# A change to a kernel

A Trainium2 kernel in raw Bass. Each change is traced through the code before it is run; then its result is given, and at the end why.

## The inputs

From the reference program:

~~~python
kernel_name = 'mk_vit_tower_d1_tok_img1024_r4_5d6909'
~~~

The reference program's inputs, by name, type and shape:

~~~text
x: float32 [16, 3, 96, 96]
L0_tok_W: float32 [768, 256]
L0_tok_b: float32 [256]
L0_tok_class_token: float32 [1, 1, 256]
L0_tok_pos_emb: float32 [1, 37, 256]
L0_attn_w_qkv: float32 [256, 768]
L0_attn_w_o: float32 [256, 256]
L0_ffn_w_queries: float32 [256, 256]
L0_ffn_keys: float32 [4, 128, 2, 32]
L0_ffn_down_embed: float32 [4096, 256]
L0_ffn_up_embed: float32 [4096, 256]
L0_ffn_w_gate: float32 [512, 256]
L0_ffn_w_up: float32 [512, 256]
L0_ffn_w_down: float32 [256, 512]
~~~

## The kernel

This version passes the check below. Parts that the changes do not touch are left out, as marked.

~~~python
import concourse.bass as bass
from concourse import mybir
from contextlib import ExitStack
F32 = mybir.dt.float32
F16 = mybir.dt.float16
F32R = mybir.dt.float32r
BF16 = mybir.dt.bfloat16
U32 = mybir.dt.uint32
ALU = mybir.AluOpType
ACT = mybir.ActivationFunctionType
AX = mybir.AxisListType
B, CIN, IMG, PATCH = 16, 3, 96, 16
SIDE = IMG // PATCH
D = 256
S = SIDE * SIDE + 1
T = B * S
KC_TOK = CIN * PATCH * PATCH // 128
DC = D // 128
H, DK = 16, 16
HP = 128 // DK
PER = 111 // S
GROUPS = [(b, min(PER, B - b)) for b in range(0, B, PER)]
ROWS = PER * S
PAIRS = H // 2
FH, NK, FN, TOPK = 4, 128, 32, 8
SLOTS = FH * TOPK
E = 4096
EX = E // NK
INTER = 512
IC = INTER // 128
Q = 4
TQ = T // Q
TQP = 160
TT = 32
TILES = TQP // TT
TP = Q * TQP
BANK = 512
HALF = T // 2
ACT_HEADS = (1, 4, 7)
SEGS = [4, 4, 6, 6, 12]
ROUND = 8
RING = 4
EPS = 1e-5
WSCALE = float(2 ** 14)
NEG = -1e30
C_ID = 0
C_COS = C_ID + 128
C_SIN = C_COS + S
C_CAUSAL = C_SIN + S
C_HEAD = C_CAUSAL + S
C_PAR = C_HEAD + HP
C_IOTA = C_PAR + 2 * DK
C_ALL = C_IOTA + 128
def valid(j):
    return min(TT, TQ - j * TT)
def vit_tower(nc, x, w_tok, b_tok, cls_tok, pos, w_qkv, w_o, w_queries, keys, down_e, up_e,
              w_gate, w_up, w_down, consts, out):
    ctx = ExitStack()
    with ctx:
        def sb(name, shape, dt=F32):
            return ctx.enter_context(nc.sbuf_tensor(name, shape, dt))
        def sem(name):
            return ctx.enter_context(nc.semaphore(name))
        con = sb("con", [128, C_ALL])
        ident = con[:, C_ID:C_ID + 128]
# ... lines 66 to 71 left out
        A = late[:, 0:slot_a_words].bitcast(F16).rearrange("p (i a q x t) -> p i a q x t", i=RING, a=2, q=Q, x=EX)
        w_at = [0]
        def late_part(*dims):
            width = dims[0] * dims[1]
            w_at[0] += width
            return late[:, w_at[0] - width:w_at[0]].rearrange("p (a b) -> p a b", a=dims[0])
# ... lines 78 to 93 left out
        big = sb("big", [128, EX * T])
        sil = big[:, :].rearrange("p (e t) -> p e t", e=EX)
        at = 0
        def part(width):
            nonlocal at
            at += width
            assert at <= EX * T
            return big[:, at - width:at]
# ... lines 102 to 108 left out
        slots = sb("slots", [128, slot_words])
        slots_h = slots[:, :].bitcast(F16)
        R = slots_h[:, 0:RING * ROUND * 128].rearrange("p (i y t) -> p i y t", i=RING, y=128)
        nat = slots[:, 0:14 * D].rearrange("p (a n) -> p a n", n=D)
        wq_nat, gate_nat, up_nat = nat[:, 0:2, :], nat[:, 2:6, :], nat[:, 6:10, :]
        down_nat = slots[:, 10 * D:14 * D].rearrange("p (a n) -> p a n", a=2)
        hn_nat = slots[:, 0:DC * T].rearrange("p (k t) -> p k t", k=DC)
        ue_flat = ue[:, :, :].rearrange("p e n -> p (e n)")
        qpad = ue_flat[:, 0:2 * B * ROWS].rearrange("p (a b r) -> p a b r", a=2, b=B)
        vblk = ue_flat[:, 2 * B * ROWS:2 * B * ROWS + B * D].rearrange("p (b c) -> p b c", b=B)
        x_re = ue_flat[:, 2 * B * ROWS:2 * B * ROWS + CIN * PATCH * IMG].rearrange(
            "p (c w n) -> p c w n", c=CIN, w=SIDE)
        xnT = actT[:, :, :].rearrange("p c t -> p (c t)")[:, 0:DC * T].rearrange("p (k t) -> p k t", k=DC)
        wqkv = part(DC * 3 * D).rearrange("p (k n) -> p k n", k=DC)
        wsw = part(DC * 2 * D).rearrange("p (k n) -> p k n", k=DC)
        wo = part(DC * D).rearrange("p (k n) -> p k n", k=DC)
        posful = part(D)
        addend = part(D)
        h = part(len(GROUPS) * D).rearrange("p (g n) -> p g n", n=D)
        keys_nat = part(FH * 2 * FN).rearrange("p (a h n) -> p a h n", h=FH, a=2)
        pr = part(2 * H * S).rearrange("p (g h s) -> p g h s", g=2, h=H)
        pT = part(2 * PAIRS * ROWS).rearrange("p (g c r) -> p g c r", g=2, c=PAIRS)
        vT = big[:, at - 2 * (H * S + PAIRS * ROWS):at - 2 * (H * S + PAIRS * ROWS) + 2 * DC * T].rearrange(
            "p (k b two s) -> p k b two s", k=DC, b=B, two=2)
        oT = part(2 * 2 * ROWS).rearrange("p (g a r) -> p g a r", g=2, a=2)
        xn = sb("xn", [128, 2, D])
        stats = sb("stats", [128, 6])
        mv = sb("mv", [128, 2])
        rs = sb("rs", [128, 4])
        red = sb("red", [128, 3, H])
# ... lines 139 to 157 left out
        rot = qT[:, :, 0:T]
        kT = sg[:, :]
        ps = ctx.enter_context(nc.psum_tensor("ps", [128, 8, 512], F32))
        def flat(bank, width):
            return ps[:, bank:bank + 2, :].rearrange("p a c -> p (a c)")[:, 0:width]
        h_dram = nc.dram_tensor("h_scratch", (T, D), F32, kind="Internal").ap()
        ld_con, ld_wtok, ld_pos, ld_bias = sem("ld_con"), sem("ld_wtok"), sem("ld_pos"), sem("ld_bias")
        ld_x = [sem(f"ld_x{c}") for c in range(CIN)]
        ld_qkv, ld_wo, ld_nat, ld_ue = sem("ld_qkv"), sem("ld_wo"), sem("ld_nat"), sem("ld_ue")
        ld_de = [sem("ld_de0"), sem("ld_de1")]
        ld_res, st_h = sem("ld_res"), sem("st_h")
        st_out = [sem("st_out0"), sem("st_out1")]
        dve_chain, act_chain, pool_chain = sem("dve_chain"), sem("act_chain"), sem("pool_chain")
        s_const, s_zero = sem("s_const"), sem("s_zero")
        pe_nat, act_nat, re_dve, re_act = sem("pe_nat"), sem("act_nat"), sem("re_dve"), sem("re_act")
        pe_patch, patch_dve, patch_act = sem("pe_patch"), sem("patch_dve"), sem("patch_act")
        pe_emb, xn_ready, pe_xn, xnT_ready = sem("pe_emb"), sem("xn_ready"), sem("pe_xn"), sem("xnT_ready")
        sw_ready, pe_qk, rope_done, kT_ready, kexp_dve, kexp_act = (
            sem("sw_ready"), sem("pe_qk"), sem("rope_done"), sem("kT_ready"), sem("kexp_dve"), sem("kexp_act"))
        pe_vT, vT_ready, pe_v, v_ready = sem("pe_vT"), sem("vT_ready"), sem("pe_v"), sem("v_ready")
        pe_sc, sc_sub, exp_done, prob_ready = sem("pe_sc"), sem("sc_sub"), sem("exp_done"), sem("prob_ready")
        pe_pT, pT_ready, pe_o, oT_ready, pe_wo = (
            sem("pe_pT"), sem("pT_ready"), sem("pe_o"), sem("oT_ready"), sem("pe_wo"))
        hn_ready, pe_hn, hn_nat_ready, hnT_ready, h_ready = (
            sem("hn_ready"), sem("pe_hn"), sem("hn_nat_ready"), sem("hnT_ready"), sem("h_ready"))
# ... lines 183 to 185 left out
        split_ready, hn_hi_ready, hn_lo_ready = sem("split_ready"), sem("hn_hi_ready"), sem("hn_lo_ready")
        pe_deT, deT_ready, pe_s, sil_ready = sem("pe_deT"), sem("deT_ready"), sem("pe_s"), sem("sil_ready")
        lg_ready, lg_exp, slots_ready = sem("lg_ready"), sem("lg_exp"), sem("slots_ready")
        pe_p, g_ready, pe_out, fin_ready = sem("pe_p"), sem("g_ready"), sem("pe_out"), sem("fin_ready")
        NG = len(GROUPS)
        NG_BANKS = 6
        def load_pixels(queue, c):
            queue.dma_start(x_sb[0:SIDE * B, c].rearrange("p a w -> p (a w)"),
                            x[:, c, :, :].rearrange("b (r a) w -> r b (a w)", r=SIDE)).then_inc(ld_x[c], 16)
        block = ctx.enter_context(nc.Block())
        @block.sync
        def _(sp):
            for c in (0, 2):
                load_pixels(sp, c)
            sp.dma_start(posful[0:ROWS, :], pos[0:1, :, :].broadcast_to([PER, S, D])).then_inc(ld_pos, 16)
            sp.dma_start(addend[0:ROWS, :], b_tok.rearrange("(a n) -> a n", a=1).broadcast_to([ROWS, D])
                         ).then_inc(ld_bias, 16)
            sp.wait_ge(ld_bias, 16)
            sp.dma_start(addend[0:ROWS:S, :], cls_tok[0, :, :].broadcast_to([PER, D])).then_inc(ld_pos, 16)
            sp.dma_start(wqkv[:, :, :], w_qkv.rearrange("(k p) n -> p k n", p=128)).then_inc(ld_qkv, 16)
            sp.dma_start(wq_nat, w_queries.rearrange("(a p) n -> p a n", p=128)).then_inc(ld_nat, 16)
            sp.dma_start(gate_nat, w_gate.rearrange("(a p) n -> p a n", p=128)).then_inc(ld_nat, 16)
            sp.dma_start(up_nat, w_up.rearrange("(a p) n -> p a n", p=128)).then_inc(ld_nat, 16)
            sp.dma_start(down_nat, w_down.rearrange("(a p) n -> p a n", p=128)).then_inc(ld_nat, 16)
            for p in range(2):
                sp.dma_start(keys_nat[:, p], keys[:, :, p, :].rearrange("h k n -> k h n")).then_inc(ld_nat, 16)
            sp.dma_start(wo[:, :, :], w_o.rearrange("(k p) n -> p k n", p=128)).then_inc(ld_wo, 16)
            for gi, (b0, n) in enumerate(GROUPS):
                sp.wait_ge(h_ready, gi + 1)
                sp.dma_start(h_dram[b0 * S:(b0 + n) * S, :], h[0:n * S, gi, :]).then_inc(st_h, 16)
            sp.wait_ge(pe_wo, NG)
            up_v = up_e.rearrange("(e p) n -> p e n", p=128)
            for c in range(4):
                w = EX // 4
                sp.dma_start(ue[:, c * w:(c + 1) * w, :], up_v[:, c * w:(c + 1) * w, :]).then_inc(ld_ue, 16)
            sp.wait_ge(st_h, 16 * NG)
            sp.wait_ge(pe_s, EX)
            for j in range(TILES):
                v = valid(j)
                for g in range(Q):
                    t0 = g * TQ + j * TT
                    sp.dma_start(resid[g * v:(g + 1) * v, j, :], h_dram[t0:t0 + v, :]).then_inc(ld_res, 16)
            for j in range(TILES):
                v = valid(j)
                sp.wait_ge(fin_ready, j + 1)
                for g in range(Q):
                    t0 = g * TQ + j * TT
                    sp.dma_start(out[t0:t0 + v, :], fin[g * v:(g + 1) * v, j % 2, :]).then_inc(st_out[j % 2], 16)
            for i in range(2):
                sp.wait_ge(st_out[i], 16 * Q * len(range(i, TILES, 2)))
        @block.gpsimd
        def _(pool):
            nc.gpsimd.memset(patchT.rearrange("p k (b s) -> p k b s", s=S)[:, :, :, 0:1], 0.0).then_inc(s_zero, 1)
            nc.gpsimd.memset(qpad, 0.0).then_inc(s_zero, 1)
            nc.gpsimd.memset(keysBD[:, :, :, :], 0.0).then_inc(s_zero, 1)
            nc.gpsimd.memset(hnT[:, :, 4 * 128:TP], 0.0).then_inc(s_zero, 1)
            pool.wait_ge(ld_qkv, 16)
            for k in range(DC):
                pair = wqkv[:, k, 0:2 * D].rearrange("p (c two) -> p c two", two=2)
                twin = wsw[:, k, :].rearrange("p (c two) -> p c two", two=2)
                nc.gpsimd.tensor_scalar(twin[:, :, 0], pair[:, :, 1], -1.0, None, ALU.mult).then_inc(sw_ready, 1)
                nc.gpsimd.tensor_copy(twin[:, :, 1], pair[:, :, 0]).then_inc(sw_ready, 1)
            for e2 in range(EX // 2 + 1):
                if e2 < EX // 2:
                    if e2 >= 2:
                        pool.wait_ge(split_ready, 2 * (e2 - 1))
                    pool.dma_start(de[:, e2 % 2, :, :],
                                   down_e[e2 * 256:(e2 + 1) * 256, :].rearrange("(a p) n -> p a n", p=128)
                                   ).then_inc(ld_de[e2 % 2], 16)
                if e2 == EX // 2 - 1:
                    pool.wait_ge(pe_sim, 2 * TILES)
                    pool.wait_ge(pe_gu, IC)
                    nc.gpsimd.memset(late[:, 0:slot_a_words], 0.0).then_inc(s_zero, 1)
                if e2 >= 1:
                    i = e2 - 1
                    pool.wait_ge(ld_de[i % 2], 16 * (i // 2 + 1))
                    if i >= 2:
                        pool.wait_ge(pe_deT, 2 * (i - 1))
                    nc.gpsimd.tensor_copy(de_hi[:, i % 2], de[:, i % 2]).then_inc(split_ready, 1)
                    pool.wait_ge(split_ready, 2 * i + 1)
                    nc.gpsimd.tensor_tensor(de_lo[:, i % 2], de[:, i % 2], de_hi[:, i % 2].bitcast(F32),
                                            ALU.subtract).then_inc(split_ready, 1)
        @block.scalar
        def _(act):
            act.dma_start(con[:, :], consts[:, :]).then_inc(ld_con, 16)
            load_pixels(act, 1)
            act.dma_start(wtok[:, :, :], w_tok.rearrange("(k p) n -> p k n", p=128)).then_inc(ld_wtok, 16)
            act.wait_ge(ld_con, 16)
            nc.scalar.copy(ident_h[:, :], ident).then_inc(s_const, 1)
            nc.scalar.copy(ident_r[:, :], ident).then_inc(s_const, 1)
            nc.scalar.copy(causal_h[:, :], con[:, C_CAUSAL:C_CAUSAL + S]).then_inc(s_const, 1)
            act.wait_ge(ld_x[CIN - 1], 16)
            for w in range(SIDE):
                nc.scalar.copy(x_re[0:SIDE * B, CIN - 1, w, :].rearrange("p (r n) -> p r n", r=PATCH),
                               x_sb[0:SIDE * B, CIN - 1, :, w * PATCH:(w + 1) * PATCH]).then_inc(re_act, 1)
            act.wait_ge(s_zero, 1)
            for u in range(1, 2 * KC_TOK, 2):
                act.wait_ge(pe_patch, u + 1)
                kc, half = divmod(u, 2)
                dst = patchT[:, kc, :].rearrange("p (b s) -> p b s", s=S)[:, :, 1:]
                dst = dst.rearrange("p b (r c) -> p c r b", c=SIDE)[:, 3 * half:3 * half + 3]
                nc.scalar.copy(dst, ps[:, u % 4, 0:3 * SIDE * B].rearrange("p (c r b) -> p c r b", c=3, b=B)
                               ).then_inc(patch_act, 1)
            nc.scalar.copy(iota_rep[:, :, :], con[:, C_IOTA:C_IOTA + 128].unsqueeze(2).broadcast_to([128, 128, ROUND])
                           ).then_inc(s_const, 1)
            for gi, (b0, n) in enumerate(GROUPS):
                act.wait_ge(pe_xn, gi + 1)
                r = n * S
                nc.scalar.copy(xnT[:, :, b0 * S:b0 * S + r],
                               ps[:, 6 + gi % 2, 0:2 * r].rearrange("p (k t) -> p k t", k=2)).then_inc(xnT_ready, 1)
            for u in range(8):
                act.wait_ge(pe_nat, u + 1)
                src = ps[:, u % 2, :].rearrange("p (a b) -> p a b", a=4)
                if u == 0:
                    dst = wqT[:, :, :].rearrange("p k (a b) -> p (k a) b", a=2)
                elif u < 3:
                    dst = gateT[:, u - 1, :].rearrange("p (a b) -> p a b", a=4)
                elif u < 5:
# ... lines 304 to 308 left out
                if dst is not None:
                    nc.scalar.copy(dst, src).then_inc(act_nat, 1)
                else:
                    act.wait_ge(s_zero, 3)
                    for hh in range(FH):
                        nc.scalar.copy(keysBD[32 * hh:32 * hh + 32, :, hh, :],
                                       ps[32 * hh:32 * hh + 32, u % 2, 0:256].rearrange("p (a b) -> p a b", a=2)
                                       ).then_inc(act_nat, 1)
            for a in range(2):
                act.wait_ge(kT_ready, a + 1)
                for hh in ACT_HEADS:
                    nc.scalar.mul(kexp[:, a, :, hh, :], kT.rearrange("p (b s) -> p b s", s=S),
                                  con[:, C_HEAD + hh:C_HEAD + hh + 1]).then_inc(kexp_act, 1)
            for c in range(DC):
                act.wait_ge(pe_vT, c + 1)
                src = ps[:, 4 * c:4 * c + 2, 0:HALF].rearrange("p a (b s) -> p a b s", s=S)
                for i in range(2):
                    nc.scalar.copy(vT[:, c, :, i, :].rearrange("p (a b) s -> p a b s", a=2), src
                                   ).then_inc(vT_ready, 1)
            def exponentials(gi):
                r = GROUPS[gi][1] * S
                act.wait_ge(sc_sub, gi + 1)
                nc.scalar.activation(pr[0:r, gi % 2], pr[0:r, gi % 2], ACT.Exp,
                                     scale=DK ** -0.5).then_inc(exp_done, 1)
            def hn_copy(gi):
                b0, n = GROUPS[gi]
                r = n * S
                act.wait_ge(pe_hn, gi + 1)
                nc.scalar.copy(hn_nat[:, :, b0 * S:b0 * S + r],
                               ps[:, 7, 0:2 * r].rearrange("p (k t) -> p k t", k=2)).then_inc(hn_nat_ready, 1)
            exponentials(0)
            exponentials(1)
            for gi, (b0, n) in enumerate(GROUPS):
                r = n * S
                act.wait_ge(pe_pT, gi + 1)
                if gi >= 2:
                    act.wait_ge(pe_o, gi - 1)
                nc.scalar.copy(pT[0:2 * S, gi % 2, :, 0:r].rearrange("p (a c) r -> p a c r", a=2),
                               ps[0:2 * S, 2:4, 0:4 * r].rearrange("p a (c r) -> p a c r", c=4)
                               ).then_inc(pT_ready, 1)
                act.wait_ge(pe_o, gi + 1)
                if gi >= 2:
                    act.wait_ge(pe_wo, gi - 1)
                nc.scalar.copy(oT[:, gi % 2, :, 0:r],
                               ps[:, 4, 0:256].rearrange("p (a r) -> p a r", a=2)[:, :, 0:r]).then_inc(oT_ready, 1)
# ... lines 354 to 357 left out
            hn_copy(NG - 1)
            act.wait_ge(s_zero, 4)
            act.wait_ge(hn_nat_ready, NG)
            for j in range(TILES):
                v = valid(j)
                nc.scalar.copy(hnT[:, :, j * 128:(j + 1) * 128].rearrange("p k (q t) -> p k q t", q=Q)[:, :, :, 0:v],
                               hn_nat.rearrange("p k (q t) -> p k q t", q=Q)[:, :, :, j * TT:j * TT + v]
                               ).then_inc(hnT_ready, 1)
            act.wait_ge(hnT_ready, TILES)
            nc.scalar.copy(hn_hi[:, :, :], hnT[:, :, :]).then_inc(hn_hi_ready, 1)
            for p in range(2):
                act.wait_ge(pe_q, p + 1)
                nc.scalar.copy(qT[:, p, :], flat(2 * p, TP)).then_inc(qT_ready, 1)
            def deT_copy(e):
                act.wait_ge(pe_deT, e + 1)
                if e >= 3:
                    act.wait_ge(pe_s, e - 2)
                nc.scalar.copy(deT[:, e % 3], ps[:, e % 2, :].bitcast(F32R)
                               .rearrange("p (i k y) -> p i k y", i=2, k=DC)).then_inc(deT_ready, 1)
            e = 0
            deT_copy(0)
            deT_copy(1)
            act.wait_ge(st_h, 16 * NG)
            for j, seg in enumerate(SEGS):
                for i in range(seg):
                    if j == TILES - 1 and i == 5:
                        act.wait_ge(lg_ready, TILES)
                        nc.scalar.activation(ex[:, :, :, :], ex[:, :, :, :], ACT.Exp).then_inc(lg_exp, 1)
                    if e + 2 < EX:
                        deT_copy(e + 2)
                    act.wait_ge(pe_s, e + 1)
                    nc.scalar.activation(sil[:, e, :], flat(2 + 2 * (e % 2), T), ACT.Silu).then_inc(sil_ready, 1)
                    e += 1
                if j < IC:
                    act.wait_ge(pe_gate, j + 1)
                    if j >= 1:
                        act.wait_ge(gu_done, j)
                    nc.scalar.activation(sg[:, :], flat(2, T), ACT.Silu).then_inc(gate_act, 1)
        @block.vector
        def _(dve):
            counts, newest = {}, []
            def chain(ins, then=dve_chain):
                counts[then] = counts.get(then, 0) + 1
                ins.then_inc(then, 1)
                newest[:] = [(then, counts[then])]
            def behind():
                dve.wait_ge(*newest[0])
            def norm(rows, src, dst, then):
                behind()
                chain(nc.vector.bn_stats(stats[0:rows, :], src))
                behind()
                chain(nc.vector.bn_aggr(mv[0:rows, :], stats[0:rows, :]))
                behind()
                v, nhalf, y, a = (rs[0:rows, i:i + 1] for i in range(4))
                bits = rs[:, :].bitcast(mybir.dt.int32)
                chain(nc.vector.tensor_scalar(v, mv[0:rows, 1:2], EPS, None, ALU.add))
                behind()
                chain(nc.vector.tensor_scalar(nhalf, v, -0.5, None, ALU.mult))
                chain(nc.vector.tensor_scalar(bits[0:rows, 3:4], bits[0:rows, 0:1], 1, None,
                                              ALU.logical_shift_right))
                behind()
                chain(nc.vector.tensor_scalar(bits[0:rows, 2:3], bits[0:rows, 3:4], -1.0, float(0x5f3759df),
                                              ALU.mult, ALU.add))
                for _ in range(3):
                    behind()
                    chain(nc.vector.scalar_tensor_tensor(a, y, nhalf, y, ALU.mult, ALU.mult))
                    behind()
                    chain(nc.vector.scalar_tensor_tensor(y, a, 1.5, y, ALU.add, ALU.mult))
                behind()
                chain(nc.vector.tensor_scalar(dst, src, mv[0:rows, 0:1], y,
                                              ALU.subtract, ALU.mult), then)
            for c in range(CIN - 1):
                dve.wait_ge(ld_x[c], 16)
                for w in range(SIDE):
                    chain(nc.vector.tensor_copy(x_re[0:SIDE * B, c, w, :].rearrange("p (r n) -> p r n", r=PATCH),
                                                x_sb[0:SIDE * B, c, :, w * PATCH:(w + 1) * PATCH]), re_dve)
            dve.wait_ge(ld_pos, 16 * 2)
            chain(nc.vector.tensor_tensor(posful[0:ROWS, :], posful[0:ROWS, :], addend[0:ROWS, :], ALU.add))
            dve.wait_ge(s_zero, 1)
            for u in range(0, 2 * KC_TOK, 2):
                dve.wait_ge(pe_patch, u + 1)
                kc = u // 2
                dst = patchT[:, kc, :].rearrange("p (b s) -> p b s", s=S)[:, :, 1:]
                dst = dst.rearrange("p b (r c) -> p c r b", c=SIDE)[:, 0:3]
                chain(nc.vector.tensor_copy(dst, ps[:, u % 4, 0:3 * SIDE * B]
                                            .rearrange("p (c r b) -> p c r b", c=3, b=B)), patch_dve)
            for gi, (b0, n) in enumerate(GROUPS):
                r = n * S
                dve.wait_ge(pe_emb, gi + 1)
                behind()
                chain(nc.vector.tensor_tensor(h[0:r, gi, :], ps[0:r, (4 + gi) % NG_BANKS, 0:D], posful[0:r, :], ALU.add))
                if gi >= 2:
                    dve.wait_ge(pe_xn, gi - 1)
                norm(r, h[0:r, gi, :], xn[0:r, gi % 2, :], xn_ready)
            cosb = con[:, C_COS:C_COS + S].unsqueeze(1).unsqueeze(1).broadcast_to([128, 2, B // 2, S])
            sinb = con[:, C_SIN:C_SIN + S].unsqueeze(1).unsqueeze(1).broadcast_to([128, 2, B // 2, S])
            for u in range(4):
                half = u % 2
                dve.wait_ge(pe_qk, u + 1)
                k0 = 4 * (u % 2)
                plain = ps[:, k0:k0 + 2, 0:HALF].rearrange("p a (b s) -> p a b s", s=S)
# ... lines 459 to 465 left out
                if u >= 2:
                    if u == 2:
                        dve.wait_ge(s_zero, 2)
                    nb = B - B % PER
                    v = [rot[:, i, 0:nb * S].rearrange("p (g i s) -> p g i s", i=PER, s=S) for i in (0, 1)]
                    base = qpad[:, half, 0:nb, :].rearrange("p (g i) r -> p g i r", i=PER)
                    for i in range(PER):
                        chain(nc.vector.tensor_tensor(base[:, :, i, i * S:(i + 1) * S], v[0][:, :, i, :],
                                                      v[1][:, :, i, :], ALU.add))
                    chain(nc.vector.tensor_tensor(qpad[:, half, nb:B, 0:S],
                                                  rot[:, 0, nb * S:].rearrange("p (b s) -> p b s", s=S),
                                                  rot[:, 1, nb * S:].rearrange("p (b s) -> p b s", s=S), ALU.add))
                else:
                    if half == 1:
                        dve.wait_ge(kexp_act, len(ACT_HEADS))
                    chain(nc.vector.tensor_tensor(kT, rot[:, 0, :], rot[:, 1, :], ALU.add), kT_ready)
                    behind()
                    for hh in range(HP):
                        if hh in ACT_HEADS:
                            continue
                        chain(nc.vector.tensor_scalar(kexp[:, half, :, hh, :], kT.rearrange("p (b s) -> p b s", s=S),
                                                      con[:, C_HEAD + hh:C_HEAD + hh + 1], None, ALU.mult), kexp_dve)
            par = con[0:2 * S, C_PAR:C_PAR + 2 * DK].unsqueeze(1).broadcast_to([2 * S, 2 * PAIRS, 2 * DK])
            for u in range(B // 2):
                dve.wait_ge(pe_v, u + 1)
                chain(nc.vector.tensor_tensor(
                    vblk[0:2 * S, 2 * u:2 * u + 2, :].rearrange("p b (c d) -> p (b c) d", d=2 * DK),
                    ps[0:2 * S, u % 4, :].rearrange("p (c d) -> p c d", d=2 * DK), par, ALU.mult), v_ready)
            def softmax_front(gi):
                r = GROUPS[gi][1] * S
                dve.wait_ge(pe_sc, gi + 1)
                if gi >= 2:
                    dve.wait_ge(pe_pT, gi - 1)
                sc = ps[0:r, 0:2, 0:HALF].rearrange("p a (h s) -> p a h s", s=S)
                behind()
                chain(nc.vector.tensor_reduce(red[0:r, 0, :].rearrange("p (a h) -> p a h", a=2), sc, AX.X, ALU.max))
                behind()
                chain(nc.vector.tensor_tensor(pr[0:r, gi % 2].rearrange("p (a h) s -> p a h s", a=2), sc,
                                              red[0:r, 0, :].rearrange("p (a h) -> p a h", a=2).unsqueeze(3)
                                              .broadcast_to([r, 2, HP, S]), ALU.subtract), sc_sub)
            def softmax_back(gi):
                r = GROUPS[gi][1] * S
                dve.wait_ge(exp_done, gi + 1)
                behind()
                chain(nc.vector.tensor_reduce(red[0:r, 1, :], pr[0:r, gi % 2], AX.X, ALU.add))
                behind()
                chain(nc.vector.reciprocal(red[0:r, 2, :], red[0:r, 1, :]))
                behind()
                chain(nc.vector.tensor_tensor(pr[0:r, gi % 2], pr[0:r, gi % 2],
                                              red[0:r, 2, :].unsqueeze(2).broadcast_to([r, H, S]), ALU.mult),
                      prob_ready)
            def hidden(gi):
                r = GROUPS[gi][1] * S
                dve.wait_ge(pe_wo, gi + 1)
                behind()
                chain(nc.vector.tensor_tensor(h[0:r, gi, :], ps[0:r, 5 + gi % 2, 0:D], h[0:r, gi, :], ALU.add), h_ready)
                if gi >= 2:
                    dve.wait_ge(pe_hn, gi - 1)
                norm(r, h[0:r, gi, :], xn[0:r, gi % 2, :], hn_ready)
            softmax_front(0)
            softmax_front(1)
            softmax_back(0)
            for gi in range(1, NG):
                softmax_back(gi)
                if gi + 1 < NG:
                    softmax_front(gi + 1)
                hidden(gi - 1)
            hidden(NG - 1)
            dve.wait_ge(hn_hi_ready, 1)
            chain(nc.vector.tensor_tensor(hn_lo[:, :, :], hnT[:, :, :], hn_hi[:, :, :].bitcast(F32), ALU.subtract),
                  hn_lo_ready)
            iota8 = con[:, C_IOTA:C_IOTA + TOPK]
            rounds = [(j, t0, min(ROUND, valid(j) - t0)) for j in range(TILES) for t0 in range(0, valid(j), ROUND)]
            def build_slots(i):
                j, t0, w = rounds[i]
                if i == 0:
                    dve.wait_ge(s_zero, 5)
                if i >= RING:
                    dve.wait_ge(pe_p, i - RING + 1)
                s_i = i % RING
                behind()
# ... lines 547 to 559 left out
            for j in range(TILES):
                for p in range(2):
                    dve.wait_ge(pe_sim, 2 * j + p + 1)
                    simv = ps[:, 6 + p, :].rearrange("p (h k) -> p h k", h=FH)
                    behind()
# ... lines 565 to 608 left out
                if j < IC:
                    dve.wait_ge(gate_act, j + 1)
                    dve.wait_ge(pe_gu, j + 1)
                    chain(nc.vector.scalar_tensor_tensor(actT[:, j, :], sg[:, :], WSCALE, flat(4, T), ALU.mult,
                                                         ALU.mult), gu_done)
            dve.wait_ge(lg_exp, 1)
            exf = ex[:, :, :, :].rearrange("p j h k -> p (j h) k")
            denf = den[:, :, :].rearrange("p j h -> p (j h)")
# ... lines 617 to 631 left out
            for i in range(RING):
                build_slots(i)
            dve.wait_ge(sil_ready, EX)
            n_p = 0
            def finish(j):
                v = valid(j)
                dve.wait_ge(pe_out, j + 1)
                if j == 0:
                    dve.wait_ge(ld_res, 16 * Q * TILES)
                if j >= 2:
                    dve.wait_ge(st_out[j % 2], 16 * Q * (j // 2))
                chain(nc.vector.scalar_tensor_tensor(fin[0:Q * v, j % 2, :], ps[0:Q * v, 4 + j % 2, 0:D],
                                                     1.0 / WSCALE, resid[0:Q * v, j, :], ALU.mult, ALU.add),
                      fin_ready)
            for i, (j, t0, w) in enumerate(rounds):
                dve.wait_ge(pe_p, i + 1)
                pv = flat(2 * (i % 2), Q * EX * w).rearrange("p (t q e) -> p q e t", e=EX, q=Q)
                dst = sil[:, :, j * 128:j * 128 + Q * valid(j)].rearrange("p e (q t) -> p q e t", q=Q)
# ... lines 650 to 661 left out
        def _(pe):
# ... lines 663 to 680 left out
            pe.wait_ge(ld_wtok, 16)
            def rows_T(gi, ready, bank, done):
                r = GROUPS[gi][1] * S
                pe.wait_ge(ready, gi + 1)
                for k in range(DC):
                    last = tr(ps[:, bank, k * r:(k + 1) * r], xn[0:r, gi % 2, k * 128:(k + 1) * 128],
                              ident[0:r, 0:r])
                last.then_inc(done, 1)
            for gi, (b0, n) in enumerate(GROUPS):
                r = n * S
                for k in range(KC_TOK):
                    last = mm(ps[0:r, (4 + gi) % NG_BANKS, 0:D], patchT[:, k, b0 * S:b0 * S + r], wtok[:, k, :],
                              start=(k == 0), stop=(k == KC_TOK - 1))
                last.then_inc(pe_emb, 1)
                if gi >= 1:
                    if gi >= 3:
                        pe.wait_ge(xnT_ready, gi - 2)
                    rows_T(gi - 1, xn_ready, 6 + (gi - 1) % 2, pe_xn)
            pe.wait_ge(xnT_ready, NG - 2)
            rows_T(NG - 1, xn_ready, 6 + (NG - 1) % 2, pe_xn)
            pe.wait_ge(ld_nat, 16 * 6)
            blocks = []
            blocks.append([wq_nat[:, a, k * 128:(k + 1) * 128] for k in range(2) for a in range(2)])
            for src in (gate_nat, up_nat):
                for k in range(2):
                    blocks.append([src[:, a, k * 128:(k + 1) * 128] for a in range(4)])
            for k2 in range(2):
                blocks.append([down_nat[:, a, k * 128:(k + 1) * 128] for k in (2 * k2, 2 * k2 + 1) for a in range(2)])
            blocks.append([keys_nat[:, p].rearrange("p h n -> p (h n)") for p in range(2)])
            for u, bl in enumerate(blocks):
                if u >= 2:
                    pe.wait_ge(act_nat, u - 1)
                for i, src in enumerate(bl):
                    last = tr(ps[:, u % 2, i * 128:(i + 1) * 128], src, ident)
                last.then_inc(pe_nat, 3 if u == len(blocks) - 1 else 1)
            pe.wait_ge(xnT_ready, NG)
            pe.wait_ge(sw_ready, 2 * DC)
            pe.wait_ge(act_nat, 7 + FH)
            for u in range(4):
                if u >= 2:
                    pe.wait_ge(rope_done, u - 1)
                for i, w in enumerate((wqkv, wsw)):
                    for a in range(2):
                        for k in range(DC):
                            c = (u + 2) % 4
                            last = mm(ps[:, 4 * (u % 2) + 2 * i + a, 0:HALF], w[:, k, c * 128:(c + 1) * 128],
                                      xnT[:, k, a * HALF:(a + 1) * HALF], start=(k == 0), stop=(k == DC - 1))
                last.then_inc(pe_qk, 1)
            for c in range(DC):
                pe.wait_ge(rope_done, 3 + c)
                for a in range(2):
                    for k in range(DC):
                        last = mm(ps[:, 4 * c + a, 0:HALF], wqkv[:, k, 2 * D + c * 128:2 * D + (c + 1) * 128],
                                  xnT[:, k, a * HALF:(a + 1) * HALF], start=(k == 0), stop=(k == DC - 1))
                last.then_inc(pe_vT, 1)
            pe.wait_ge(vT_ready, 4)
            for u in range(B // 2):
                if u >= 4:
                    pe.wait_ge(v_ready, u - 3)
                for i in range(2):
                    b = 2 * u + i
                    for c in range(DC):
                        last = tr(ps[0:2 * S, u % 4, i * D + c * 128:i * D + (c + 1) * 128],
                                  vT[:, c, b, :, :].rearrange("p two s -> p (two s)"), ident)
                last.then_inc(pe_v, 1)
            pe.wait_ge(v_ready, B // 2)
            pe.wait_ge(kexp_dve, 2 * (HP - len(ACT_HEADS)))
            pe.wait_ge(kexp_act, 2 * len(ACT_HEADS))
            pe.wait_ge(s_const, 4)
            pe.wait_ge(ld_wo, 16)
            def scores(gi, a):
                b0, n = GROUPS[gi]
                r = n * S
                if gi >= 1 and a == 0:
                    pe.wait_ge(sc_sub, gi)
                bank = a
                mm(ps[0:r, bank, 0:HALF], ident_h[0:r, 0:r],
                   causal_h[0:r, :].unsqueeze(1).broadcast_to([r, HP, S]), start=True, stop=False)
                for i in range(n):
                    last = mm(ps[0:r, bank, 0:HALF], qpad[:, a, b0 + i, 0:r],
                              kexp[:, a, b0 + i].rearrange("p h s -> p (h s)"), start=False, stop=(i == n - 1))
                if a == 1:
                    last.then_inc(pe_sc, 1)
            def probs_T(gi):
                r = GROUPS[gi][1] * S
                pe.wait_ge(prob_ready, gi + 1)
                if gi >= 1:
                    pe.wait_ge(pT_ready, gi)
                for c in range(PAIRS):
                    last = tr(ps[0:2 * S, 2 + c // 4, (c % 4) * r:(c % 4 + 1) * r],
                              pr[0:r, gi % 2, 2 * c:2 * c + 2, :].rearrange("p h s -> p (h s)"), ident[0:r, 0:r])
                last.then_inc(pe_pT, 1)
# ... lines 773 to 786 left out
            def project(gi):
                r = GROUPS[gi][1] * S
                pe.wait_ge(oT_ready, gi + 1)
                if gi >= 2:
                    pe.wait_ge(h_ready, gi - 1)
                for k in range(DC):
                    last = mm(ps[0:r, 5 + gi % 2, 0:D], oT[:, gi % 2, k, 0:r], wo[:, k, :], start=(k == 0),
                              stop=(k == DC - 1))
                last.then_inc(pe_wo, 1)
            for gi in range(2):
                for a in range(2):
                    scores(gi, a)
            for gi in range(NG):
                probs_T(gi)
                if gi + 2 < NG:
                    scores(gi + 2, 0)
                attend(gi)
                if gi + 2 < NG:
                    scores(gi + 2, 1)
                project(gi)
                if gi >= 1:
                    if gi >= 2:
                        pe.wait_ge(hn_nat_ready, gi - 1)
                    rows_T(gi - 1, hn_ready, 7, pe_hn)
            pe.wait_ge(hn_nat_ready, NG - 1)
            rows_T(NG - 1, hn_ready, 7, pe_hn)
            pe.wait_ge(hnT_ready, TILES)
# ... lines 814 to 821 left out
            def sims(j, p):
                if j >= 1:
                    pe.wait_ge(sim_read, 2 * (j - 1) + p + 1)
                mm(ps[:, 6 + p, :], qT[:, p, j * 128:(j + 1) * 128],
                   keysBD[:, p, :, :].rearrange("p h k -> p (h k)"), start=True, stop=True).then_inc(pe_sim, 1)
            pe.wait_ge(qT_ready, 2)
            sims(0, 0)
            sims(0, 1)
            def tokens(src, k, a):
                if a == 0:
                    return src[:, k, 0:BANK]
                return src[:, k, BANK:TP].rearrange("p (q t) -> p q t", q=Q)[:, :, 0:valid(TILES - 1)]
            width = (BANK, T - BANK)
            def gated(bank, w, c, done):
                for a in range(2):
                    for k in range(DC):
                        last = mm(ps[:, bank + a, 0:width[a]], w[:, k, c * 128:(c + 1) * 128], tokens(hnT, k, a),
                                  start=(k == 0), stop=(k == DC - 1))
                last.then_inc(done, 1)
            def de_T(e):
                i = (e // 2) % 2
                if e % 2 == 0:
                    pe.wait_ge(split_ready, 2 * (e // 2 + 1))
                if e >= 2:
                    pe.wait_ge(deT_ready, e - 1)
                for n, src in enumerate((de_hi, de_lo)):
                    for k in range(DC):
                        last = tr(ps[:, e % 2, (2 * n + k) * 128:(2 * n + k + 1) * 128].bitcast(F32R),
                                  src[:, i, e % 2, k * 128:(k + 1) * 128], ident_r[:, :])
                last.then_inc(pe_deT, 1)
# ... lines 852 to 856 left out
            for j, seg in enumerate(SEGS):
                for _ in range(seg):
# ... lines 859 to 863 left out
                    for a in range(2):
                        parts = [(i, src, k) for k in range(DC) for i, src in ((0, hn_hi), (0, hn_lo), (1, hn_hi))]
                        for n, (i, src, k) in enumerate(parts):
                            last = mm(ps[:, 2 + 2 * (e % 2) + a, 0:width[a]], deT[:, e % 3, i, k, :],
                                      tokens(src, k, a), start=(n == 0), stop=(n == len(parts) - 1))
                    last.then_inc(pe_s, 1)
                    e += 1
                if j < IC:
# ... lines 872 to 937 left out
_INS = ["x", "L0_tok_W", "L0_tok_b", "L0_tok_class_token", "L0_tok_pos_emb", "L0_attn_w_qkv", "L0_attn_w_o",
        "L0_ffn_w_queries", "L0_ffn_keys", "L0_ffn_down_embed", "L0_ffn_up_embed", "L0_ffn_w_gate",
        "L0_ffn_w_up", "L0_ffn_w_down"]
def kernel(**inputs):
# ... lines 942 to 946 left out
    for name in _INS:
        a = _np.ascontiguousarray(inputs[name])
        arrays[f"in_{name}"] = a
        args.append(nc.dram_tensor(f"in_{name}", a.shape, mybir.dt.from_np(a.dtype), kind="ExternalInput").ap())
    c = constants()
    arrays["in_consts"] = c
    args.append(nc.dram_tensor("in_consts", c.shape, F32, kind="ExternalInput").ap())
    out = nc.dram_tensor("out_0", (T, D), F32, kind="ExternalOutput").ap()
# ... lines 955 to 958 left out
~~~

## The check

Each version is built for the chip and then run in the instruction-level simulator with its race detector on. The run must end, and the outputs must be finite and agree with the reference within bounds. A version can fail by a data race, a semaphore race, a deadlock, NaN or inf, wrong values, a read of memory that it has not written, or a refusal by the build. The simulator fills memory that was never written with NaN and refuses most reads of bytes that still belong to an earlier tile. The race detector takes semaphore waits and drains, with what follows from them, as order. Queue order serves between TensorE's matmuls and transposes, except in the row-tile case below; on another engine it does not order a compute instruction's write after an earlier compute instruction's read, whatever the distance. It also counts as data races, when nothing orders them, two engines on one PSUM bank and 32-partition quadrant, reads included; two matmuls from different row tiles of one tiling mode into one bank and quadrant; and two Pool instructions in which different Q7 cores both read or both write the same 16 partitions, the cores being counted from each operand's start partition. A wait on an engine's compute instruction covers its earlier compute instructions. Most reads of SBUF or PSUM bytes last written under another tensor's name are refused, padding included.

## Change 1, to the kernel above

~~~diff
--- before.py
+++ after.py
@@ -113,6 +113,7 @@
         wq_nat, gate_nat, up_nat = nat[:, 0:2, :], nat[:, 2:6, :], nat[:, 6:10, :]
         down_nat = slots[:, 10 * D:14 * D].rearrange("p (a n) -> p a n", a=2)
         hn_nat = slots[:, 0:DC * T].rearrange("p (k t) -> p k t", k=DC)
+        vT = slots[:, DC * T:3 * DC * T].rearrange("p (k b two s) -> p k b two s", k=DC, b=B, two=2)
         ue_flat = ue[:, :, :].rearrange("p e n -> p (e n)")
         qpad = ue_flat[:, 0:2 * B * ROWS].rearrange("p (a b r) -> p a b r", a=2, b=B)
         vblk = ue_flat[:, 2 * B * ROWS:2 * B * ROWS + B * D].rearrange("p (b c) -> p b c", b=B)
@@ -128,8 +129,6 @@
         keys_nat = part(FH * 2 * FN).rearrange("p (a h n) -> p a h n", h=FH, a=2)
         pr = part(2 * H * S).rearrange("p (g h s) -> p g h s", g=2, h=H)
         pT = part(2 * PAIRS * ROWS).rearrange("p (g c r) -> p g c r", g=2, c=PAIRS)
-        vT = big[:, at - 2 * (H * S + PAIRS * ROWS):at - 2 * (H * S + PAIRS * ROWS) + 2 * DC * T].rearrange(
-            "p (k b two s) -> p k b two s", k=DC, b=B, two=2)
         oT = part(2 * 2 * ROWS).rearrange("p (g a r) -> p g a r", g=2, a=2)
         xn = sb("xn", [128, 2, D])
         stats = sb("stats", [128, 6])
@@ -172,8 +171,8 @@
         pe_nat, act_nat, re_dve, re_act = sem("pe_nat"), sem("act_nat"), sem("re_dve"), sem("re_act")
         pe_patch, patch_dve, patch_act = sem("pe_patch"), sem("patch_dve"), sem("patch_act")
         pe_emb, xn_ready, pe_xn, xnT_ready = sem("pe_emb"), sem("xn_ready"), sem("pe_xn"), sem("xnT_ready")
-        sw_ready, pe_qk, rope_done, kT_ready, kexp_dve, kexp_act = (
-            sem("sw_ready"), sem("pe_qk"), sem("rope_done"), sem("kT_ready"), sem("kexp_dve"), sem("kexp_act"))
+        sw_ready, q_ready, pe_qk, rope_done, kT_ready, kexp_dve, kexp_act = (
+            sem("sw_ready"), sem("q_ready"), sem("pe_qk"), sem("rope_done"), sem("kT_ready"), sem("kexp_dve"), sem("kexp_act"))
         pe_vT, vT_ready, pe_v, v_ready = sem("pe_vT"), sem("vT_ready"), sem("pe_v"), sem("v_ready")
         pe_sc, sc_sub, exp_done, prob_ready = sem("pe_sc"), sem("sc_sub"), sem("exp_done"), sem("prob_ready")
         pe_pT, pT_ready, pe_o, oT_ready, pe_wo = (
@@ -189,13 +188,14 @@
         pe_p, g_ready, pe_out, fin_ready = sem("pe_p"), sem("g_ready"), sem("pe_out"), sem("fin_ready")
         NG = len(GROUPS)
         NG_BANKS = 6
+        NORMED_AT = {2: NG - 2, 6: NG - 1}
         def load_pixels(queue, c):
             queue.dma_start(x_sb[0:SIDE * B, c].rearrange("p a w -> p (a w)"),
                             x[:, c, :, :].rearrange("b (r a) w -> r b (a w)", r=SIDE)).then_inc(ld_x[c], 16)
         block = ctx.enter_context(nc.Block())
         @block.sync
         def _(sp):
-            for c in (0, 2):
+            for c in range(CIN - 1):
                 load_pixels(sp, c)
             sp.dma_start(posful[0:ROWS, :], pos[0:1, :, :].broadcast_to([PER, S, D])).then_inc(ld_pos, 16)
             sp.dma_start(addend[0:ROWS, :], b_tok.rearrange("(a n) -> a n", a=1).broadcast_to([ROWS, D])
@@ -217,6 +217,7 @@
             up_v = up_e.rearrange("(e p) n -> p e n", p=128)
             for c in range(4):
                 w = EX // 4
+                sp.wait_ge(pe_s, 4 * (c + 1))
                 sp.dma_start(ue[:, c * w:(c + 1) * w, :], up_v[:, c * w:(c + 1) * w, :]).then_inc(ld_ue, 16)
             sp.wait_ge(st_h, 16 * NG)
             sp.wait_ge(pe_s, EX)
@@ -268,7 +269,7 @@
         @block.scalar
         def _(act):
             act.dma_start(con[:, :], consts[:, :]).then_inc(ld_con, 16)
-            load_pixels(act, 1)
+            load_pixels(act, CIN - 1)
             act.dma_start(wtok[:, :, :], w_tok.rearrange("(k p) n -> p k n", p=128)).then_inc(ld_wtok, 16)
             act.wait_ge(ld_con, 16)
             nc.scalar.copy(ident_h[:, :], ident).then_inc(s_const, 1)
@@ -288,12 +289,17 @@
                                ).then_inc(patch_act, 1)
             nc.scalar.copy(iota_rep[:, :, :], con[:, C_IOTA:C_IOTA + 128].unsqueeze(2).broadcast_to([128, 128, ROUND])
                            ).then_inc(s_const, 1)
-            for gi, (b0, n) in enumerate(GROUPS):
+            def xn_copy(gi):
+                b0, n = GROUPS[gi]
                 act.wait_ge(pe_xn, gi + 1)
                 r = n * S
                 nc.scalar.copy(xnT[:, :, b0 * S:b0 * S + r],
                                ps[:, 6 + gi % 2, 0:2 * r].rearrange("p (k t) -> p k t", k=2)).then_inc(xnT_ready, 1)
+            for gi in range(NG - 2):
+                xn_copy(gi)
             for u in range(8):
+                if u in NORMED_AT:
+                    xn_copy(NORMED_AT[u])
                 act.wait_ge(pe_nat, u + 1)
                 src = ps[:, u % 2, :].rearrange("p (a b) -> p a b", a=4)
                 if u == 0:
@@ -321,7 +327,7 @@
                                   con[:, C_HEAD + hh:C_HEAD + hh + 1]).then_inc(kexp_act, 1)
             for c in range(DC):
                 act.wait_ge(pe_vT, c + 1)
-                src = ps[:, 4 * c:4 * c + 2, 0:HALF].rearrange("p a (b s) -> p a b s", s=S)
+                src = ps[:, 2 + 2 * c:4 + 2 * c, 0:HALF].rearrange("p a (b s) -> p a b s", s=S)
                 for i in range(2):
                     nc.scalar.copy(vT[:, c, :, i, :].rearrange("p (a b) s -> p a b s", a=2), src
                                    ).then_inc(vT_ready, 1)
@@ -431,8 +437,6 @@
                 for w in range(SIDE):
                     chain(nc.vector.tensor_copy(x_re[0:SIDE * B, c, w, :].rearrange("p (r n) -> p r n", r=PATCH),
                                                 x_sb[0:SIDE * B, c, :, w * PATCH:(w + 1) * PATCH]), re_dve)
-            dve.wait_ge(ld_pos, 16 * 2)
-            chain(nc.vector.tensor_tensor(posful[0:ROWS, :], posful[0:ROWS, :], addend[0:ROWS, :], ALU.add))
             dve.wait_ge(s_zero, 1)
             for u in range(0, 2 * KC_TOK, 2):
                 dve.wait_ge(pe_patch, u + 1)
@@ -441,6 +445,8 @@
                 dst = dst.rearrange("p b (r c) -> p c r b", c=SIDE)[:, 0:3]
                 chain(nc.vector.tensor_copy(dst, ps[:, u % 4, 0:3 * SIDE * B]
                                             .rearrange("p (c r b) -> p c r b", c=3, b=B)), patch_dve)
+            dve.wait_ge(ld_pos, 16 * 2)
+            chain(nc.vector.tensor_tensor(posful[0:ROWS, :], posful[0:ROWS, :], addend[0:ROWS, :], ALU.add))
             for gi, (b0, n) in enumerate(GROUPS):
                 r = n * S
                 dve.wait_ge(pe_emb, gi + 1)
@@ -471,10 +477,11 @@
                     base = qpad[:, half, 0:nb, :].rearrange("p (g i) r -> p g i r", i=PER)
                     for i in range(PER):
                         chain(nc.vector.tensor_tensor(base[:, :, i, i * S:(i + 1) * S], v[0][:, :, i, :],
-                                                      v[1][:, :, i, :], ALU.add))
+                                                      v[1][:, :, i, :], ALU.add), q_ready)
                     chain(nc.vector.tensor_tensor(qpad[:, half, nb:B, 0:S],
                                                   rot[:, 0, nb * S:].rearrange("p (b s) -> p b s", s=S),
-                                                  rot[:, 1, nb * S:].rearrange("p (b s) -> p b s", s=S), ALU.add))
+                                                  rot[:, 1, nb * S:].rearrange("p (b s) -> p b s", s=S), ALU.add),
+                          q_ready)
                 else:
                     if half == 1:
                         dve.wait_ge(kexp_act, len(ACT_HEADS))
@@ -486,11 +493,12 @@
                         chain(nc.vector.tensor_scalar(kexp[:, half, :, hh, :], kT.rearrange("p (b s) -> p b s", s=S),
                                                       con[:, C_HEAD + hh:C_HEAD + hh + 1], None, ALU.mult), kexp_dve)
             par = con[0:2 * S, C_PAR:C_PAR + 2 * DK].unsqueeze(1).broadcast_to([2 * S, 2 * PAIRS, 2 * DK])
-            for u in range(B // 2):
-                dve.wait_ge(pe_v, u + 1)
-                chain(nc.vector.tensor_tensor(
-                    vblk[0:2 * S, 2 * u:2 * u + 2, :].rearrange("p b (c d) -> p (b c) d", d=2 * DK),
-                    ps[0:2 * S, u % 4, :].rearrange("p (c d) -> p c d", d=2 * DK), par, ALU.mult), v_ready)
+            def values(pairs):
+                for u in pairs:
+                    dve.wait_ge(pe_v, u + 1)
+                    chain(nc.vector.tensor_tensor(
+                        vblk[0:2 * S, 2 * u:2 * u + 2, :].rearrange("p b (c d) -> p (b c) d", d=2 * DK),
+                        ps[0:2 * S, 2 + u % 4, :].rearrange("p (c d) -> p c d", d=2 * DK), par, ALU.mult), v_ready)
             def softmax_front(gi):
                 r = GROUPS[gi][1] * S
                 dve.wait_ge(pe_sc, gi + 1)
@@ -523,8 +531,10 @@
                     dve.wait_ge(pe_hn, gi - 1)
                 norm(r, h[0:r, gi, :], xn[0:r, gi % 2, :], hn_ready)
             softmax_front(0)
+            values(range(0, B // 4))
+            softmax_back(0)
+            values(range(B // 4, B // 2))
             softmax_front(1)
-            softmax_back(0)
             for gi in range(1, NG):
                 softmax_back(gi)
                 if gi + 1 < NG:
@@ -692,12 +702,10 @@
                     last = mm(ps[0:r, (4 + gi) % NG_BANKS, 0:D], patchT[:, k, b0 * S:b0 * S + r], wtok[:, k, :],
                               start=(k == 0), stop=(k == KC_TOK - 1))
                 last.then_inc(pe_emb, 1)
-                if gi >= 1:
+                if 1 <= gi < NG - 1:
                     if gi >= 3:
                         pe.wait_ge(xnT_ready, gi - 2)
                     rows_T(gi - 1, xn_ready, 6 + (gi - 1) % 2, pe_xn)
-            pe.wait_ge(xnT_ready, NG - 2)
-            rows_T(NG - 1, xn_ready, 6 + (NG - 1) % 2, pe_xn)
             pe.wait_ge(ld_nat, 16 * 6)
             blocks = []
             blocks.append([wq_nat[:, a, k * 128:(k + 1) * 128] for k in range(2) for a in range(2)])
@@ -708,6 +716,10 @@
                 blocks.append([down_nat[:, a, k * 128:(k + 1) * 128] for k in (2 * k2, 2 * k2 + 1) for a in range(2)])
             blocks.append([keys_nat[:, p].rearrange("p h n -> p (h n)") for p in range(2)])
             for u, bl in enumerate(blocks):
+                if u in NORMED_AT:
+                    gi = NORMED_AT[u]
+                    pe.wait_ge(xnT_ready, gi - 1)
+                    rows_T(gi, xn_ready, 6 + gi % 2, pe_xn)
                 if u >= 2:
                     pe.wait_ge(act_nat, u - 1)
                 for i, src in enumerate(bl):
@@ -730,24 +742,9 @@
                 pe.wait_ge(rope_done, 3 + c)
                 for a in range(2):
                     for k in range(DC):
-                        last = mm(ps[:, 4 * c + a, 0:HALF], wqkv[:, k, 2 * D + c * 128:2 * D + (c + 1) * 128],
+                        last = mm(ps[:, 2 + 2 * c + a, 0:HALF], wqkv[:, k, 2 * D + c * 128:2 * D + (c + 1) * 128],
                                   xnT[:, k, a * HALF:(a + 1) * HALF], start=(k == 0), stop=(k == DC - 1))
                 last.then_inc(pe_vT, 1)
-            pe.wait_ge(vT_ready, 4)
-            for u in range(B // 2):
-                if u >= 4:
-                    pe.wait_ge(v_ready, u - 3)
-                for i in range(2):
-                    b = 2 * u + i
-                    for c in range(DC):
-                        last = tr(ps[0:2 * S, u % 4, i * D + c * 128:i * D + (c + 1) * 128],
-                                  vT[:, c, b, :, :].rearrange("p two s -> p (two s)"), ident)
-                last.then_inc(pe_v, 1)
-            pe.wait_ge(v_ready, B // 2)
-            pe.wait_ge(kexp_dve, 2 * (HP - len(ACT_HEADS)))
-            pe.wait_ge(kexp_act, 2 * len(ACT_HEADS))
-            pe.wait_ge(s_const, 4)
-            pe.wait_ge(ld_wo, 16)
             def scores(gi, a):
                 b0, n = GROUPS[gi]
                 r = n * S
@@ -793,9 +790,26 @@
                     last = mm(ps[0:r, 5 + gi % 2, 0:D], oT[:, gi % 2, k, 0:r], wo[:, k, :], start=(k == 0),
                               stop=(k == DC - 1))
                 last.then_inc(pe_wo, 1)
-            for gi in range(2):
-                for a in range(2):
-                    scores(gi, a)
+            pe.wait_ge(q_ready, 2 * (PER + 1))
+            pe.wait_ge(kexp_dve, 2 * (HP - len(ACT_HEADS)))
+            pe.wait_ge(kexp_act, 2 * len(ACT_HEADS))
+            pe.wait_ge(s_const, 4)
+            scores(0, 0)
+            scores(0, 1)
+            pe.wait_ge(vT_ready, 4)
+            for u in range(B // 2):
+                if u >= 4:
+                    pe.wait_ge(v_ready, u - 3)
+                for i in range(2):
+                    b = 2 * u + i
+                    for c in range(DC):
+                        last = tr(ps[0:2 * S, 2 + u % 4, i * D + c * 128:i * D + (c + 1) * 128],
+                                  vT[:, c, b, :, :].rearrange("p two s -> p (two s)"), ident)
+                last.then_inc(pe_v, 1)
+            scores(1, 0)
+            scores(1, 1)
+            pe.wait_ge(v_ready, B // 2)
+            pe.wait_ge(ld_wo, 16)
             for gi in range(NG):
                 probs_T(gi)
                 if gi + 2 < NG:
~~~

### Trace

1. Hunks in order.
- `vT` moves from `big` (over `pr`/`pT`) to `slots` words DC*T..3*DC*T.
- New semaphore `q_ready`; constant `NORMED_AT = {2: NG-2, 6: NG-1}`.
- Pixel loads: SP takes c=0,1, ACT takes c=2.
- Each `ue` DMA gains `sp.wait_ge(pe_s, 4*(c+1))`.
- ACT: `xn_copy` 0..NG-3, then NG-2 and NG-1 inside the `pe_nat` loop.
- ACT reads `vT` PSUM at banks 2+2c, 3+2c.
- DVE: the `posful` add moves behind the patch copies; `qpad` writes count on `q_ready`; `values` reads banks 2+u%4 and is split around `softmax_back(0)`; `softmax_front(1)` comes later.
- PE: last two `rows_T` move into the blocks loop; `vT` matmuls go to banks 2..5; scores(0) precede the v transposes, scores(1) follow them; the waits are regrouped.

2. Constants. SIDE=6, S=37, T=592, DC=2, PER=3, NG=6 (five groups of 3, one of 1), HALF=296, EX=32.

3. `vT` in `slots`. Words 1184..3552; `nat` already spans 0..3584 of that tensor, so it is in bounds. Does the ACT write hit unread `nat` bytes? The writer waits `pe_wait`-style on `act.wait_ge(pe_vT, c + 1)`. PE issues those matmuls after every block transpose, and a wait on one PE instruction covers its earlier ones. The DMA writes are covered by `pe.wait_ge(ld_nat, 16 * 6)`: four nat loads plus two key loads make 96. `hn_nat` occupies 0..1184 and is disjoint. `R` overlaps, but it is built long after the v transposes, which DVE has followed through `pe_v`. Each copy fills one of the two duplicates for all 16 images, so four copies write all 1184 columns of each k; both are read only after `vT_ready` 4, under the same tensor name.

4. Could something else live in that part of `slots`? Lines 102 to 108 are left out. The nat DMAs of SP have no wait against pixels or the expert loads, and `vT` lies inside their range; the printed views give no overlap beyond those of step 3. With `vT` gone from `big`, early writes of `pr` no longer touch it.

5. Pixels. DVE copies `range(CIN - 1)`, waiting `ld_x[0]`, `ld_x[1]`; ACT waits `ld_x[2]`. One DMA per semaphore; every channel is loaded. Closed.

6. `ue` waits. Thresholds 4, 8, 12, 16 are below EX=32. Does PE need `ue` before `pe_s` 16? Its output section comes after the expert loop; parts of that loop are left out, and no printed line waits `ld_ue`. SP owes nothing else before then: all `h` stores were issued ahead, and ACT's `st_h` wait is met by them. A later write to `ue` is also safer for `qpad` and `vblk`. Closed as far as printed.

7. Norm transposes. In the embedding loop gi=1..4 issue rows_T(0..3); gi=3 waits `xnT_ready` 1 for bank 6, gi=4 waits 2 for bank 7. At u=2: gi=4 waits `xnT_ready` 3, meaning bank 6 (copy 2) is evacuated. At u=6: gi=5 waits 4, bank 7 (copy 3). Is there a cycle? ACT does copies 0..3, nat 0, nat 1, xn_copy(4), nat 2..5, xn_copy(5), nat 6, 7. PE does blocks 0, 1, rows_T(4), blocks 2..5, rows_T(5), blocks 6, 7. The orders match; block 2 needs `act_nat` 1 and block 6 needs 5, both before the ACT copy at that point. DVE norm(4) needs `pe_xn` 3, norm(5) needs 4, both issued before the blocks. No cycle.

8. Do blocks now overwrite embedding banks that DVE has yet to read? Embedding banks (4+gi)%6 are 4, 5, 0, 1, 2, 3. Blocks write 0 and 1. Before block 0, rows_T(3) waited `xn_ready` 4, so DVE has finished reading groups 2 and 3, that is banks 0 and 1. Groups 4 and 5 sit in banks 2 and 3, which blocks and ACT's nat copies do not touch. The qk matmuls reuse banks 2 and 3 only after `xnT_ready` 6, which follows norm(5). Closed.

9. `posful` add. It waits `ld_pos` 32, the total of both DMAs; the first `h` add is preceded by `behind()`, now on this add. Closed.

10. qk and `vT` banks. u=2 uses 0..3, u=3 uses 4..7. `vT` c=0 writes 2 and 3 after `rope_done` 3, c=1 writes 4 and 5 after `rope_done` 4. Are both products read when `rope_done` rises? The lines are left out, but u=2's matmuls rewrite all four banks on the same signal. DVE at u=3 reads 4..7 while ACT reads 2 and 3: separate banks.

11. `q_ready`. Each half does three strips plus one for image 15: 4, so 8 in total, equal to `2 * (PER + 1)`. All come from DVE in order. `newest` now holds `q_ready`, so the next `behind()` still covers the `rot` reads. The removed ordering through `v_ready` is replaced by this wait before scores(0); zero fills of `qpad` follow transitively through DVE's `s_zero` 2. `kexp_dve` 10, `kexp_act` 6, `s_const` 4 all precede scores(0). Banks 0 and 1 were last read by DVE at u=2, covered by `q_ready` 8.

12. v transposes. Banks 2..5 were read by ACT; `pe.wait_ge(vT_ready, 4)` covers two copies for each of two c. u=4 rewrites bank 2 after `v_ready` 1; u=7 rewrites bank 5 after 4. Meanwhile DVE softmax reads only banks 0 and 1.

13. Is there a deadlock in the new order? DVE: front(0) on `pe_sc` 1, values 0..3, back(0) on `exp_done` 1, values 4..7, front(1) on `pe_sc` 2. PE u=7 needs `v_ready` 4, given before back(0). ACT exponentials(0) needs `sc_sub` 1, given by front(0). PE scores(1) needs `sc_sub` 1, then raises `pe_sc` 2; exponentials(1) follows front(1). Then probs_T(0) has `prob_ready` 1. It runs through.

14. Later PSUM use. probs_T writes 2 and 3, attend's printed reader uses bank 4, project 5 and 6. PE waits `v_ready` 8 first, so all of DVE's reads of 2..5 are done and `vblk` is written. `ld_wo` is waited before project. The body of attend is left out. `red` reuse: front(1) starts with `behind()` on `v_ready` 8, covering back(0) and front(0).

15. `vblk` over `x_re`: its readers, the patch transposes, precede `pe_v` on PE. `vblk` and `qpad` are disjoint in `ue_flat`. One extra semaphore fits within the 256 on the core, of which some are reserved.

16. Weighing: no fault was found. The riskiest new access is the block transposes into banks 0 and 1 while norms 4 and 5 still run, closed by rows_T(3)'s `pe.wait_ge(ready, gi + 1)`; next is scores(0) ahead of the v work, closed by `pe.wait_ge(q_ready, 2 * (PER + 1))`. The remaining doubt lies in omitted lines. The forecast is a pass.

Verdict before the run: it passes the check (chance of passing: 88 in 100).

### Result

The version passed the check.

## Why change 1 passed

A near version failed with a data race:

~~~text
RaceCondition: Single-core race (core 0)
WRITE(big) without proper synchronization with prior op READ(big) which is PE instruction #163, but this WRITE is only synchronized with PE instructions through #162.
Prior Instruction I-1849 :  PE Matmult wait:S[vT_ready]>=4 out=[dt.float32@ps_set+1024:[[4096, 74], [1, 128]]] in=[dt.float32@con_set:[[407, 128], [1, 128]], dt.float32@big_set+15072:[[18944, 128], [1, 74]]] start_tensor_calc=True stop_tensor_calc=True is_transpose=True tile_size=(128, 128) tile_position=(0, 0) 
[cut]
~~~

From that version to this one:

~~~diff
--- before.py
+++ after.py
@@ -114,4 +114,5 @@
         down_nat = slots[:, 10 * D:14 * D].rearrange("p (a n) -> p a n", a=2)
         hn_nat = slots[:, 0:DC * T].rearrange("p (k t) -> p k t", k=DC)
+        vT = slots[:, DC * T:3 * DC * T].rearrange("p (k b two s) -> p k b two s", k=DC, b=B, two=2)
         ue_flat = ue[:, :, :].rearrange("p e n -> p (e n)")
         qpad = ue_flat[:, 0:2 * B * ROWS].rearrange("p (a b r) -> p a b r", a=2, b=B)
@@ -129,6 +130,4 @@
         pr = part(2 * H * S).rearrange("p (g h s) -> p g h s", g=2, h=H)
         pT = part(2 * PAIRS * ROWS).rearrange("p (g c r) -> p g c r", g=2, c=PAIRS)
-        vT = big[:, at - 2 * (H * S + PAIRS * ROWS):at - 2 * (H * S + PAIRS * ROWS) + 2 * DC * T].rearrange(
-            "p (k b two s) -> p k b two s", k=DC, b=B, two=2)
         oT = part(2 * 2 * ROWS).rearrange("p (g a r) -> p g a r", g=2, a=2)
         xn = sb("xn", [128, 2, D])
~~~

The place most likely to break is the storage of `vT`. In the earlier layout `vT` starts where `pr` starts in `big` and covers all of it. That was safe in the kernel before this change, because scores were issued only after every v transpose and DVE took all eight `pe_v` waits before `softmax_front(0)`.

The change puts `scores(0, 1)` ahead of the v transposes. `softmax_front(0)` now waits on PE only through `pe_sc`, so its write of `pr` can run while PE still reads `vT`.

The near version has this order with `vT` still in `big`. Its message names a WRITE(big) ordered only through PE #162 against a READ(big) by #163, a transpose waiting on `vT_ready` 4. The output at `ps_set+1024` is bank 2, where the first v transpose writes. The writer is cut; it is likely the subtract into `pr`.

The line that prevents this is `vT = slots[:, DC * T:3 * DC * T]`. There `act.wait_ge(pe_vT, c + 1)` places the ACT write after PE's reads of `nat`, and `hn_nat` ends at word 1184, where `vT` begins. The deciding rule, that an overlapping write needs synchronization with a prior read, comes from the message.

The trace in hindsight. Steps 3 and 4 decided it: `vT` is disjoint from `hn_nat`, ordered after the `nat` reads, and "early writes of `pr` no longer touch it". Step 16 ranks the bank 0 and 1 transposes and scores(0) as riskiest, while the near run puts the hazard in the `pr` overlap that step 4 closes in one clause. Steps 4, 6, 10 and 14 rest partly on left-out lines: other views of `slots`, the place of the `ld_ue` wait, the `rope_done` increment and `attend`. The pass settles those doubts for the simulator; a chip was not run.

To carry over. When a reorder lets a softmax start before earlier transposes have finished reading, check whether its output buffer shares bytes with their source and whether any wait still orders that write after those reads.
